# A change to a kernel

A Trainium2 kernel in raw Bass. Each change is traced through the code before it is run; then its result is given, and at the end why.

## The inputs

The reference program's inputs, by name, type and shape:

~~~text
x: float32 [4, 256, 256]
ctx_1024: float32 [4, 4096, 256]
L0_xattn_Wq: float32 [256, 256]
L0_xattn_bq: float32 [256]
L0_xattn_Wk: float32 [256, 256]
L0_xattn_bk: float32 [256]
L0_xattn_Wv: float32 [256, 256]
L0_xattn_bv: float32 [256]
L0_xattn_Wh: float32 [256, 256]
L0_xattn_bh: float32 [256]
L0_attn_Wqkv: float32 [256, 768]
L0_attn_bqkv: float32 [768]
L0_attn_Wout: float32 [256, 256]
L0_attn_bout: float32 [256]
L0_attn_omega: float32 [2, 16, 16, 32]
L0_attn_quad_nodes: float32 [2]
L0_attn_quad_weights: float32 [2]
L0_ffn_w_gate: int32 [768, 256]
L0_ffn_w_up: int32 [768, 256]
L0_ffn_w_down: int32 [256, 768]
~~~

## The kernel

This version passes the check below. Parts that the changes do not touch are left out, as marked.

~~~python
import concourse.bass as bass
from concourse import mybir
from contextlib import ExitStack
FP32 = mybir.dt.float32
FP32R = mybir.dt.float32r
BF16 = mybir.dt.bfloat16
INT32 = mybir.dt.int32
ALU = mybir.AluOpType
ACT = mybir.ActivationFunctionType
AX = mybir.AxisListType
B, S, D = 4, 256, 256
T = 4096
H = 16
DH = D // H
P = 128
CI = D // P
ST = S // P
CH = 512
NCH = T // CH
TT = CH // P
GH = 4
G = H // GH
STEPS = TT * G
PAIRS = TT // 2
QUAD = 2 * 2
M, R = 32, 2
F = R * M
HID = 768
HB = HID // P
EPS = 1e-5
QUANT = 1.0 / 127.0
KEY_PART = (0, 0, 1)
QUERY_PART = (0, 1, 0)
SLOTS = len(KEY_PART)
HALF = H // CI
ROWS = P // 2
SHIFT = 2 * HALF
LAG = 2
NPROB = 4
AHEAD = 5
BANKS_ALONE = 4
SAMPLE = 64
DEN_LEAST, DEN_MOST = 2.0 ** -40, 2.0 ** 40
VALUE_SLOTS = {3: 0, 5: 1}
KEY_SLOTS = {9: 0, 13: 1}
SPLIT_SLOT = 15
SETUP_PASS = 5
UNITS = {0: ("k", 0, 0), 1: ("k", 0, 1), 4: ("k", 1, 0), 5: ("k", 1, 1),
         8: ("v", 0, 0), 10: ("v", 1, 0), 12: ("v", 2, 0), 13: ("v", 3, 0)}
VECTOR_ONLY = ("ln0", "kbd", "qcopy", "qcopy0", "fullmax", "o", "ss0", "ss1", "norm0", "norm1",
               *(f"gate{k}" for k in range(HB)))
HEAD = ["ln0", "ln0T", "q", "kbd", "max0", "max1", "max2", "max3", "maxT"]
HEAD_GENERAL = ["ln0", "ln0T", "q", "qcopy0", "fullmax", "maxT", "qcopy"]
LINEAR = ["feat1", "A0", "A1", "feat2", "A2", "A3", "pv0", "feat3", "A4", "A5", "feat4", "A6", "A7", "pv1", "feat5",
          "A8", "A9", "feat6", "A10", "A11", "pv2", "feat7", "A12", "A13", "A14", "A15", "pv3"]
LINEAR_AT = [QUAD * quad + place for quad in range(10, 22)
             for place in ((2, 3) if quad % QUAD == 0 else (0, 1, 2) if quad % QUAD == 3 else (0, 1))]
AT = {"o": 1, "oT0": 3, "oT1": 4, "yT": 19, "wh": 20, "ln1T": 24, "qk0": 25, "ss0": 25, "qk1": 26, "ss1": 26, "v": 28,
      "norm0": 34, "qkT0": 35, "norm1": 36, "qkT1": 36, "feat0": 37, **dict(zip(LINEAR, LINEAR_AT)),
      "o2T0": 88, "o2T1": 89, "y2T": 92, "wout": 93, "ln2T": 98, "gu0": 99, "gate0": 100, "gu1": 101, "gate1": 104,
      "gu2": 105, "gate2": 108, "gu3": 109, "gate3": 114, "gu4": 115, "gate4": 116, "gu5": 117, "gate5": 120,
      "down": 121}
TAIL = list(AT)
HEAD_AT = {"ln0": 94, "ln0T": 102, "q": 106, "kbd": 110, "max0": 112, "max1": 114, "max2": 116, "max3": 118,
           "maxT": 122}
WARM = {"yT": 18, "ln1T": 10, "qkT0": 15, "qkT1": 11, "y2T": 3, "ln2T": 10, "gu0": 3, "down": 5}
NORMALISED = TAIL.index("oT1") + 1
FEATS = [f"feat{p}" for p in range(H // 2)]
GATES = [f"gu{k}" for k in range(HB)]
ACT_BEHIND = {**{n: 1 - AT[n] % 2 for n in FEATS}, **{n: 1 - AT[n] % 2 for n in GATES}}
NEEDS = {"maxT": "max3", "oT0": "o", "oT1": "o", "qk1": "ln1T", "v": "ln1T", "qkT0": "norm0", "qkT1": "norm1",
# ... lines 72 to 75 left out
class Signals(dict):
    NAMES = ("ctx_in", "ctx_split",
# ... lines 78 to 87 left out
    def __init__(self, sem, prefix, head):
        for name in self.NAMES:
            self[name] = sem(prefix + name)
        self["k_stacked"] = [sem(prefix + "k_stacked0"), sem(prefix + "k_stacked1")]
        self.stages = {
            "product": ([n for n in head if n not in VECTOR_ONLY], [n for n in TAIL if n not in VECTOR_ONLY]),
            "operand": (head, TAIL),
            "powered": (["ln0"], ["wh", "norm0", "norm1", "wout"]),
            "acted": ([], FEATS + GATES), "kfeat": ([], [f"A{h}" for h in range(H)]),
        }
    def at(self, kind, clock, name):
        heads, tails, is_tail = clock
        per_head, per_tail = self.stages[kind]
        total = (per_tail if is_tail else per_head).index(name) + 1
        if per_head:
            total = heads * len(per_head) + total
        if per_tail:
            total = tails * len(per_tail) + total
        return total
    def bank(self, clock, name):
        return self.stages["product"][clock[2]].index(name)
    def ready(self, clock, name, banks):
        stages, products = self.stages["operand"][clock[2]], self.stages["product"][clock[2]]
        i, k = stages.index(name), products.index(name)
        need = NEEDS.get(name)
        i = stages.index(need) if need in stages else i - 1
        if k >= banks:
            i = max(i, stages.index(products[k - banks]))
        return self.at("operand", clock, stages[i])
class Interleaved(Signals):
    def __init__(self, sem, prefix):
        super().__init__(sem, prefix, HEAD)
        self.order = [(0, n) for n in HEAD]
        for b in range(B):
            self.order += [(tail, n) for step in range(BS) for tail, n in stages_of(b, step)]
        self.order += [(B - 1, n) for n in TAIL]
        self.rank = {}
        for kind, (per_head, per_tail) in self.stages.items():
            members = [s for s in self.order if s[1] in per_head or s[1] in per_tail]
            self.rank[kind] = {s: i + 1 for i, s in enumerate(members)}
    def at(self, kind, clock, name):
        return self.rank[kind][(clock[1] if clock[2] else clock[0], name)]
    def ready(self, clock, name, banks):
        batch = clock[1] if clock[2] else clock[0]
        mine = TAIL if clock[2] else HEAD
        need = NEEDS.get(name) or mine[mine.index(name) - 1]
        least = self.rank["operand"][(batch, need)]
        products = [s for s in self.order if s in self.rank["product"]]
        k = products.index((batch, name))
        if banks == 1 and k:
            least = max(least, self.rank["operand"][products[k - 1]])
        elif self.bank(clock, name) >= banks:
            least = max(least, self.rank["operand"][products[k - banks]])
        return least
BS = NCH * STEPS
STACKED = 16 * SLOTS * CI
Q_STACKED = 16 * SLOTS * CI
def stages_of(b, step):
    tails = [(b - 1, n) for n in TAIL if b and AT[n] == step]
    heads = [(b + 1, n) for n in HEAD if b + 1 < B and HEAD_AT[n] == step]
    return tails + heads
def perceiver(nc, x, ctxT, wqT, bq, wkT, bk, wvT, bv, whT, bh, wqkv, bqkv, wout, bout,
              omega, nodes, weights, wgT, wuT, wdT, out):
    ctx = ExitStack()
    with ctx:
        def sb(name, shape, dt=FP32):
            return ctx.enter_context(nc.sbuf_tensor(name, shape, dt))
        def sem(name):
            return ctx.enter_context(nc.semaphore(name))
        def scratch(name, shape, dt):
            return nc.dram_tensor(name, shape, dt, kind="Internal").ap()
# ... lines 159 to 163 left out
        wq_sb, wh_sb, wout_sb = sb("wq_sb", [P, CI, D]), sb("wh_sb", [P, CI, D]), sb("wout_sb", [P, CI, D])
        wqkv_sb = sb("wqkv_sb", [P, CI, 3 * D])
# ... lines 166 to 172 left out
        bqkv_sb = sb("bqkv_sb", [P, 3 * D])
        node, weight = sb("node", [P, 1]), sb("weight", [P, 1])
        node_neg, clip_most, clip_least = sb("node_neg", [P, 1]), sb("clip_most", [P, 1]), sb("clip_least", [P, 1])
        node_amp = sb("node_amp", [P, R])
        half_mask = sb("half_mask", [P, 2])
        head_mask = sb("head_mask", [P, H // 2])
        half_power, root_power = sb("half_power", [P, ST, 2 * H]), sb("root_power", [P, R])
        ident = sb("ident", [P, P])
        ident_heads = sb("ident_heads", [P, DH, HALF])[:, :, :]
        causal = sb("causal", [P, 3 * P])
        ctx_raw = sb("ctx_raw", [P, CI, CH])
        ctx_hi = [sb(f"ctx_hi{i}", [P, CI, CH], FP32R) for i in range(2)]
        ctx_lo = [sb(f"ctx_lo{i}", [P, CI, CH], FP32R) for i in range(2)]
# ... lines 186 to 198 left out
        xs, xn = sb("xs", [P, ST, D]), sb("xn", [P, ST, D])
# ... lines 200 to 202 left out
        veps, rstd = sb("veps", [P, ST]), sb("rstd", [P, ST])
# ... lines 204 to 209 left out
        ss, rnorm = sb("ss", [P, ST, 2 * H]), sb("rnorm", [P, ST, 2 * H])
# ... lines 211 to 217 left out
        hid = flat_amat.rearrange("p (k s) -> p k s", s=S)
        x_parts = [sb("x_hi", [P, CI, S], FP32R)[:, :, :], sb("x_lo", [P, CI, S], FP32R)[:, :, :]]
        gate_e, up = kfeat[:, 0, :, :], kfeat[:, 1, :, :]
        wstage = feat[:, :, :, :].rearrange("p a b c -> p (a b c)")
        wq_rows = kfeat[:, :, :, :].rearrange("p a b c -> p (a b c)")[:, 0:CI * D]
        ps_s = [ctx.enter_context(nc.psum_tensor(f"ps_s{i}", [P, 1024], FP32)) for i in range(2)]
        ps_o = ctx.enter_context(nc.psum_tensor("ps_o", [P, 1024], FP32))
        ps_p = ctx.enter_context(nc.psum_tensor("ps_p", [P, 512], FP32))
        ps_a = ctx.enter_context(nc.psum_tensor("ps_a", [P, 512], FP32))
        wk_in, wq_in, wv_in, b_in, late_in, om_in, i_in, w_ready = (
            sem(n) for n in ("wk_in", "wq_in", "wv_in", "b_in", "late_in", "om_in", "i_in", "w_ready"))
# ... lines 229 to 232 left out
        fast = Interleaved(sem, "f_")
        general = Signals(sem, "g_", HEAD_GENERAL)
        block = ctx.enter_context(nc.Block())
        def looped_passes(eng, body, p0=0):
            body(p0, 0, p0 // 2, True, False)
            with eng.Fori(0, NCH // 2 - 1) as c:
                body(c * 2 + (p0 + 1), 1, c + p0 // 2, False, False)
                body(c * 2 + (p0 + 2), 0, c + (p0 // 2 + 1), False, False)
            body(p0 + NCH - 1, 1, p0 // 2 + NCH // 2 - 1, False, True)
        def bank_of(c, name, clock, alone):
            if not alone or name == "down":
                return ps_a
            k = c.bank(clock, name) % BANKS_ALONE
            return ps_s[k // 2][:, k % 2 * 512:(k % 2 + 1) * 512]
        def head_of(b):
            return (b, b - 1, False)
        def tail_of(b):
            return (b + 2, b, True)
        def stages_at(b, step):
            return [(n, tail_of(of) if n in TAIL else head_of(of)) for of, n in stages_of(b, step)]
        def head_of_step(g, j):
            return j // CI * HALF + CI * g + j % CI
        def head_general(b):
            return (b, b, False)
        def tail_general(b):
            return (b + 1, b, True)
        def wr(a):
            return a.rearrange("(i p) n -> p i n", p=P)
        @block.sync
        def _(sp):
            def reg(value):
                return value if isinstance(value, int) else sp.to_reg(value)
            def address(value):
                return value if isinstance(value, int) else sp.snap(value)
            def wait_all(*pairs):
                pairs = [(s, reg(v)) for s, v in pairs]
                for s, v in pairs:
                    sp.wait_ge(s, v)
            def load_ctx(c, ppb, q):
                b, t0 = address((q // ppb) % B), address((q % NCH) * CH)
                if not (isinstance(q, int) and q == 0):
                    wait_all((c["ctx_split"], q))
                src = ctxT.rearrange("b (i p) t -> p b i t", p=P)
                sp.dma_start(ctx_raw[:, :, :],
                             src[:, bass.ds(b, 1), :, bass.ds(t0, CH)].rearrange("p b i t -> p (b i) t")
                             ).then_inc(c["ctx_in"], 16)
            def write_keys(c, q, par):
                for j in range(CI):
                    wait_all((c["k_out"], q * 2 + (j + (2 if c is general else 1))))
                    sp.dma_start(kscr[par][:, j, :, :].rearrange("i p t -> p i t"),
                                 kparts[:, :, j, :].bitcast(FP32)).then_inc(c["k_written"], 16)
            def stack_keys(c, q, par, used=None):
                wait_all((c["k_written"], q * 32 + 32), *([used] if used else []))
                for j in range(CI):
                    for n in range(SLOTS):
                        row = j * ROWS + SHIFT + n * DH
                        sp.dma_start(kstack[par][row:row + DH, :, :].bitcast(FP32),
                                     kscr[par][KEY_PART[n], j].rearrange("(d h) t -> d h t", d=DH)
                                     ).then_inc(c["k_stacked"][par], 16)
            def load_x(c, b, *waits):
                b = address(b)
                wait_all(*waits)
                sp.dma_start(xs[:, :, :],
                             x[bass.ds(b, 1), :, :].rearrange("b (i p) d -> p (b i) d", p=P)).then_inc(c["x_in"], 16)
            def load_head(c, b, *waits):
                b = address(b)
                wait_all(*waits)
                sp.dma_start(xh[:, :, :],
                             x[bass.ds(b, 1), :, :].rearrange("b (i p) d -> p (b i) d", p=P)).then_inc(c["h_in"], 16)
            def write_queries(c, clock):
                wait_all((c["operand"], c.at("operand", clock, "q")))
                sp.dma_start(qscr.rearrange("i j p s -> p (i j) s"),
                             qparts[:, :, :, :].rearrange("p i j s -> p (i j) s").bitcast(FP32)
                             ).then_inc(c["q_written"], 16)
            def stack_queries(c, heads, into):
                wait_all((c["q_written"], heads * 16 + 16))
                for j in range(CI):
                    for n in range(SLOTS):
                        row = j * ROWS + SHIFT + n * DH
                        sp.dma_start(into[row:row + DH, :, :].bitcast(FP32),
                                     qscr[QUERY_PART[n], j].rearrange("(d h) s -> d h s", d=DH)
                                     ).then_inc(c["q_stacked"], 16)
            def write_output(c, clock):
                wait_all((c["operand"], c.at("operand", clock, "oT1")))
                for t in range(ST):
                    sp.dma_start(oscr[:, t * P:(t + 1) * P, :].rearrange("h s d -> s h d"),
                                 y[:, t, :].rearrange("p (h d) -> p h d", h=H)).then_inc(c["o_written"], 16)
            def regroup_output(c, tails):
                wait_all((c["o_written"], tails * 32 + 32))
                sp.dma_start(y[:, :, :], oscr.rearrange("(t a) (u s) d -> (a u) t (s d)", t=ST, u=S // DH)
                             ).then_inc(c["o_in"], 16)
            def store(c, clock, b):
                b = address(b)
                wait_all((c["operand"], c.at("operand", clock, "down")))
                sp.dma_start(out[bass.ds(b, 1), :, :].rearrange("b (i p) d -> p (b i) d", p=P),
                             y[:, :, :]).then_inc(c["stored"], 16)
            sp.dma_start(wstage[:, 0:CI * D].rearrange("p (i n) -> p i n", i=CI), wr(wkT)).then_inc(wk_in, 16)
            load_ctx(fast, NCH, 0)
            load_head(fast, 0)
            sp.dma_start(b_rows[:, 0:CI], bq).then_inc(b_in, 16)
            sp.dma_start(b_rows[:, CI:2 * CI], bk).then_inc(b_in, 16)
            for t in range(2):
                sp.dma_start(bv_pair[:, t * H:(t + 1) * H, :].rearrange("p h d -> p (h d)"),
                             bv.partition_broadcast(P)).then_inc(b_in, 16)
            sp.dma_start(wq_rows.rearrange("p (i n) -> p i n", i=CI), wr(wqT)).then_inc(wq_in, 16)
            sp.dma_start(wstage[:, CI * D:2 * CI * D].rearrange("p (i n) -> p i n", i=CI), wr(wvT)).then_inc(wv_in, 16)
            load_ctx(fast, NCH, 1)
            write_keys(fast, 0, 0)
            write_queries(fast, head_of(0))
            stack_keys(fast, 0, 0)
            stack_queries(fast, 0, qstacks[0])
            load_ctx(fast, NCH, 2)
            write_keys(fast, 1, 1)
            for b in range(B):
                for p in range(NCH):
                    q = b * NCH + p
                    if p == 0 and b:
                        load_x(fast, b - 1,
                               *([(fast["operand"], fast.at("operand", tail_of(b - 2), "down"))] if b > 1 else []))
                        write_output(fast, tail_of(b - 1))
                    if q + 1 < B * NCH:
                        stack_keys(fast, q + 1, 1 - p % 2, (fast["scores"], q * STEPS) if q else None)
                    if p == 0 and b:
                        regroup_output(fast, b - 1)
                    if q + 3 < B * NCH:
                        load_ctx(fast, NCH, q + 3)
                    if p == 1 and b + 1 < B:
                        load_head(fast, b + 1, (fast["product"], fast.at("product", head_of(b), "ln0T")))
                    if q + 2 < B * NCH:
# ... lines 362 to 374 left out
            with sp.If(sp.value_load(verdict_int[0:1, 0:1]) < 1):
# ... lines 376 to 406 left out
                sp.wait_ge(c["stored"], B * 16 + 16)
                sp.wait_ge(c["k_stacked"][0], (B * NCH + 1) * STACKED)
                sp.wait_ge(c["k_stacked"][1], (B * NCH) * STACKED)
                sp.wait_ge(c["ctx_in"], (2 * B * NCH + 2) * 16)
        @block.tensor
        def _(pe):
# ... lines 413 to 429 left out
            def project_keys(q, j):
                pe.wait_ge(fast["ctx_split"], q + 1)
                if j:
                    pe.wait_ge(fast["k_out"], q * 2 + 1)
                elif q:
                    pe.wait_ge(fast["v_ready"], q * PAIRS)
                for part in range(CI):
                    project(fast, ("k", j, part), q, q % 2)
# ... lines 438 to 451 left out
            def project_free(c, unit, q, vt):
                kind, j, part = unit
                if kind == "k" and part == 0:
                    pe.wait_ge(c["k_out"], q * 2 + (j + 1))
                    if j == 0:
                        pe.wait_ge(c["ctx_split"], q + 1)
                        pe.wait_ge(c["v_ready"], vt + 1)
                elif kind == "v":
                    pe.wait_ge(c["v_ready"], vt + (j + 1))
                    if j == 0:
                        pe.wait_ge(c["k_out"], q * 2 + 3)
            def transpose_blocks(bank, src):
                for i in range(CI):
                    for s in range(ST):
                        last = nc.tensor.transpose(bank[:, i * S + s * P:i * S + (s + 1) * P],
                                                   src[:, s, i * P:(i + 1) * P], ident[:, :])
                return last
            def rows(bank, w, n, col=0):
                for t in range(ST):
                    for k in range(CI):
                        last = mm(bank[:, t * n:(t + 1) * n], xT[:, k, t * P:(t + 1) * P], w[:, k, col:col + n],
                                  start=k == 0, stop=k == CI - 1)
                return last
# ... lines 475 to 546 left out
            def down_part(c, k, bank, clock=None):
                if clock is not None:
                    pe.wait_ge(c["operand"], c.at("operand", clock, f"gate{k}"))
                for t in range(ST):
                    last = mm(bank[:, t * D:(t + 1) * D], hid[:, k, t * P:(t + 1) * P], wd_sb[:, k, :],
                              start=k + t == 0, stop=k == HB - 1, skip_group_check=True)
                return last
            def warm(bank, count):
                for _ in range(count):
                    mm(bank[:, 0:P], ident[:, :], ident[:, :], start=True, stop=True)
            def products(c, names, clock, alone=False):
                for name in names:
                    if alone and c is fast:
                        warm(ps_o, WARM.get(name, 0))
                    if alone and name[:4] == "gate" and name != "gate0":
                        down_part(c, int(name[4:]) - 1, ps_a, clock)
                    if name not in VECTOR_ONLY:
                        stage(c, name, clock, alone)
# ... lines 565 to 578 left out
            def score(c, s, par, queries):
                i, g = s // G, s % G
                for j in (0, 2, 1, 3):
                    half, u = divmod(head_of_step(g, j), HALF)
                    rows = slice(half * ROWS, (half + 1) * ROWS)
                    last = mm(ps_s[s % 2][:, j * S:(j + 1) * S],
                              kstack[par][rows, u, i * P:(i + 1) * P], queries[rows, u, :], start=True, stop=True)
                last.then_inc(c["scores"], 1)
# ... lines 587 to 603 left out
            def fast_scores(b, q, s):
                n = q * STEPS + s
                if n >= LAG:
                    pe.wait_ge(fast["exp_done"], n - LAG + 1)
                score(fast, s, q % 2, qstacks[b % 2])
            def fast_values(n):
                b, q, s = n // BS, n // STEPS, n % STEPS
                if b and n % BS == 0:
                    pe.wait_ge(fast["operand"], fast.at("operand", tail_of(b - 1), "o"))
                value_product(fast, n, s, q % 2, q % NCH == 0, q % NCH == NCH - 1, q * TT + s // G)
            def fast_slot(b, p, s):
                q = b * NCH + p
                if s in VALUE_SLOTS and q + 1 < B * NCH:
                    project_values(q + 1, VALUE_SLOTS[s])
                if s in KEY_SLOTS and q + 2 < B * NCH:
                    project_keys(q + 2, KEY_SLOTS[s])
                for name, clock in stages_at(b, p * STEPS + s):
                    products(fast, [name], clock)
# ... lines 622 to 641 left out
            for b in range(B):
                for p in range(NCH):
                    q = b * NCH + p
                    if p == 0:
                        pe.wait_ge(fast["q_stacked"], (b + 1) * Q_STACKED)
                        pe.wait_ge(fast["operand"], fast.at("operand", head_of(b), "maxT"))
                    if p == 0 and b == 1:
                        pe.wait_ge(late_in, 16 * 15)
                        pe.wait_ge(w_ready, 1)
                    pe.wait_ge(fast["k_stacked"][p % 2], (q // 2 + 1) * STACKED)
                    for s in range(0, STEPS, QUAD):
                        n = q * STEPS + s
# ... lines 654 to 673 left out
            with pe.If(pe.value_load(verdict_int[0:1, 0:1]) < 1):
# ... lines 675 to 681 left out
                with pe.Fori(0, B) as b:
                    products(c, ["ln0T", "q"], head_general(b))
                    def maximum_pass(p, par, half, first, last_chunk):
                        pe.wait_ge(c["k_stacked"][par], (b * NCH + half) * STACKED + STACKED)
                        if first:
                            pe.wait_ge(c["operand"], c.at("operand", head_general(b), "qcopy0"))
                        q, n0 = b * (2 * NCH) + p, b * BS + p * STEPS
                        for s in range(STEPS):
# ... lines 690 to 704 left out
                    def general_attend(p, par, half, first, last_chunk):
                        attend_pass(c, b, b * (2 * NCH) + p, b * BS + (p - NCH) * STEPS,
                                    b * (NCH * TT) + (p - NCH) * TT, b * NCH + half, par, first, last_chunk,
                                    not last_chunk)
                    looped_passes(pe, general_attend, NCH)
                    products(c, TAIL, tail_general(b), True)
        @block.gpsimd
        def _(pool):
            pool.memset(om_sb[:, :, :], 0.0).then_inc(setup_pool, 1)
            pool.memset(ident[:, :], 0.0)
            pool.memset(causal[:, :], 1.0)
            pool.memset(half_power[:, :, :], -0.5)
            pool.memset(root_power[:, :], 0.5).then_inc(setup_pool, 1)
            pool.drain()
            pool.affine_select(out=ident[:, :], in_=ident[:, :], compare_op=ALU.not_equal, fill=1.0,
                               base=0, pattern=[[-1, P]], channel_multiplier=1).then_inc(setup_pool, 1)
            for k in (0, 2):
                blk = causal[:, k * P:(k + 1) * P]
                last = pool.affine_select(out=blk, in_=blk, compare_op=ALU.is_ge, fill=0.0,
                                          base=0, pattern=[[1, P]], channel_multiplier=-1)
            last.then_inc(setup_pool, 1)
            def power(c, name, clock):
                pool.wait_ge(c["variance"], c.at("powered", clock, name))
                if name[:4] == "norm":
                    n = int(name[4:])
                    pool.tensor_tensor(rnorm[:, n, :], ss[:, n, :], half_power[:, n, :], ALU.pow
                                       ).then_inc(c["powered"], 1)
                else:
                    pool.tensor_tensor(rstd[:, :], veps[:, :], half_power[:, :, 0], ALU.pow
                                       ).then_inc(c["powered"], 1)
            power(fast, "ln0", head_of(0))
            pool.wait_ge(setup_dve, 4)
            pool.wait_ge(fast["k_stacked"][1], STACKED)
            for dst, src in ((wh_sb, whT), (wout_sb, wout), (wqkv_sb, wqkv)):
                pool.dma_start(dst[:, :, :], wr(src)).then_inc(late_in, 16)
            for dst, src in ((bh_sb, bh), (bout_sb, bout), (bqkv_sb, bqkv), (node_amp, nodes)):
                pool.dma_start(dst[:, :], src.partition_broadcast(P)).then_inc(late_in, 16)
            for k in range(2 * R):
                r = k % R
                pool.dma_start(node[k * M:(k + 1) * M, :], nodes[r:r + 1].partition_broadcast(M)).then_inc(late_in, 16)
                pool.dma_start(weight[k * M:(k + 1) * M, :], weights[r:r + 1].partition_broadcast(M)).then_inc(late_in, 16)
            for h in range(H):
                row, col = (h % 8) * DH, (h % 2) * F
                pool.dma_start(om_sb[row:row + DH, h // 2, col:col + F],
                             omega[h * DH:(h + 1) * DH, :]).then_inc(om_in, 16)
            pool.dma_start(wg_int, wr(wgT)).then_inc(i_in, 16)
            for k in range(CI):
                pool.dma_start(wu_int[k], wuT[k * P:(k + 1) * P, :]).then_inc(i_in, 16)
            pool.dma_start(wd_sb[:, :, :].bitcast(INT32), wr(wdT)).then_inc(i_in, 16)
            def masked(c, p, clock):
                pool.wait_ge(c["acted"], c.at("acted", clock, f"feat{p}"))
                for k in range(2):
                    pool.tensor_tensor(kfeat[:, p % 2, k, :], feat[:, p % 2, 1, :],
                                       half_mask[:, k:k + 1].to_broadcast([P, S]), ALU.mult
                                       ).then_inc(c["kfeat"], 1)
            def stage(c, name, clock):
                if name in FEATS:
                    masked(c, FEATS.index(name), clock)
                elif name in ("ln0", "wh", "norm0", "norm1", "wout"):
                    power(c, name, clock)
            pool.wait_ge(setup_pow, 1)
            pool.tensor_tensor(node_amp[:, :], node_amp[:, :], root_power[:, :], ALU.pow).then_inc(setup_pow, 1)
            for b in range(B):
                for step in range(BS):
                    for name, clock in stages_at(b, step):
                        stage(fast, name, clock)
            for name in TAIL:
                stage(fast, name, tail_of(B - 1))
            pool.wait_ge(judged, 3)
            with pool.If(pool.value_load(verdict_int[0:1, 0:1]) < 1):
                pool.wait_ge(fast["landed"], 1)
                with pool.Fori(0, B) as b:
                    power(general, "ln0", head_general(b))
# ... lines 778 to 780 left out
        def _(act):
            def probabilities(c, n, s):
                act.wait_ge(c["scores"], n + 1)
                act.wait_ge(c["pv_done"], n + 1)
                nc.scalar.activation(probs[s % NPROB][:, :], ps_s[s % 2][:, :], ACT.Exp,
                                     scale=float(DH) ** -0.5).then_inc(c["exp_done"], 1)
            def stage(c, name, clock, alone=False):
                if name in FEATS:
                    p = FEATS.index(name)
                    act.wait_ge(c["operand"], c.at("operand", clock, name))
                    nc.scalar.activation(feat[:, p % 2, :, :], feat[:, p % 2, :, :], ACT.Exp, bias=node_neg[:, :]
                                         ).then_inc(c["acted"], 1)
                else:
                    k = GATES.index(name)
                    act.wait_ge(c["product"], c.at("product", clock, name))
                    bank = bank_of(c, name, clock, alone)
                    nc.scalar.activation(gate_e[:, k % 2, :], bank[:, 0:S], ACT.Exp, scale=-QUANT)
                    nc.scalar.activation(up[:, k % 2, :], bank[:, S:2 * S], ACT.Copy).then_inc(c["acted"], 1)
            def loop_of_steps(c, b):
                with act.Fori(0, 2) as half:
                    for s in range(BS // 2):
                        probabilities(c, b * BS + half * (BS // 2) + s, s % STEPS)
            act.wait_ge(setup_dve, 2)
# ... lines 804 to 808 left out
            for n in range(B * BS):
                act.wait_ge(fast["scores"], n + 1)
                if n >= AHEAD:
                    act.wait_ge(fast["pv_done"], n - AHEAD + 1)
                nc.scalar.activation(probs[n % AHEAD][:, :], ps_s[n % 2][:, :], ACT.Exp,
                                     scale=float(DH) ** -0.5).then_inc(fast["exp_done"], 1)
                for name in FEATS + GATES:
                    if n >= BS and AT[name] + ACT_BEHIND[name] == n % BS:
# ... lines 817 to 828 left out
        def _(dve):
            v = nc.vector
            def cut(hi, lo, src):
                v.tensor_copy(hi, src)
                dve.drain()
                return v.tensor_tensor(lo, src, hi.bitcast(FP32), ALU.subtract)
            def split_ctx(c, q, par):
                dve.wait_ge(c["ctx_in"], q * 16 + 16)
                cut(ctx_hi[par][:, :, :], ctx_lo[par][:, :, :], ctx_raw[:, :, :]).then_inc(c["ctx_split"], 1)
            def keys_out(c, q, j):
                dve.wait_ge(c["k_proj"], q * 2 + (j + 1))
                if j == 0 and not (isinstance(q, int) and q == 0):
                    dve.wait_ge(c["k_written"], q * 32)
                bias = bk_sb[:, j:j + 1]
                v.tensor_scalar(kparts[:, 0, j, :], ps_p[:, :], bias, None, ALU.add)
                dve.drain()
                v.scalar_tensor_tensor(kparts[:, 1, j, :], ps_p[:, :], bias, kparts[:, 0, j, :].bitcast(FP32),
                                       ALU.add, ALU.subtract).then_inc(c["k_out"], 1)
            def values_out(c, vt, tile, par, steps_before):
                dve.wait_ge(c["v_proj"], vt + (tile + 1))
                if tile == 0 and steps_before is not None:
                    dve.wait_ge(c["pv_done"], steps_before + NPROB)
                v.tensor_tensor(values[par][:, tile, :, 0:DH],
                                ps_p[:, 0:D].rearrange("p (h d) -> p h d", h=H),
                                bv_sb[:, :].rearrange("p (h d) -> p h d", h=H), ALU.add).then_inc(c["v_ready"], 1)
            def fast_values_out(q, pair):
                dve.wait_ge(fast["v_proj"], q * PAIRS + pair + 1)
                if pair == 0 and q >= 2:
                    dve.wait_ge(fast["pv_done"], (q - 1) * STEPS)
                v.tensor_tensor(values[q % 2][:, 2 * pair:2 * pair + 2, :, 0:DH].rearrange("p t h d -> p (t h) d"),
                                ps_p[:, :].rearrange("p (n d) -> p n d", d=DH), bv_pair[:, :, :],
                                ALU.add).then_inc(fast["v_ready"], 1)
            def layernorm(c, name, clock):
                src, dst = (xh, xh) if name == "ln0" else (xs, xn)
# ... lines 863 to 867 left out
                dve.drain()
                v.tensor_scalar(veps[:, :], mv[:, :, 1], EPS, None, ALU.add).then_inc(c["variance"], 1)
                dve.wait_ge(c["powered"], c.at("powered", clock, name))
                for t in range(ST):
                    last = v.tensor_scalar(dst[:, t, :], src[:, t, :], mv[:, t, 0:1], rstd[:, t:t + 1],
                                           ALU.subtract, ALU.mult)
                return last
            def normalise(bank, t, floor):
                heads = bank[:, :].rearrange("p (h c) -> p h c", c=32)
                if floor is None:
                    v.tensor_scalar(den_in[:, 0, :], heads[:, :, DH], DEN_LEAST, DEN_MOST, ALU.max, ALU.min)
                    v.reciprocal(rden[:, :], heads[:, :, DH])
                    dve.drain()
                    v.tensor_tensor(den_in[:, 1, :], den_in[:, 0, :], heads[:, :, DH], ALU.is_equal)
                    dve.drain()
                    v.tensor_reduce(den_ok[:, 1:2], den_in[:, 1, :], AX.X, ALU.min)
                    dve.drain()
                    v.tensor_tensor(den_ok[:, 0:1], den_ok[:, 0:1], den_ok[:, 1:2], ALU.min)
                else:
                    v.tensor_scalar(rden[:, :], heads[:, :, DH], floor, None, ALU.max)
                    dve.drain()
                    v.reciprocal(rden[:, :], rden[:, :])
                    dve.drain()
                    return v.tensor_tensor(y[:, t, :].rearrange("p (h d) -> p h d", d=DH), heads[:, :, 0:DH],
                                           rden[:, :].unsqueeze(2).to_broadcast([P, H, DH]), ALU.mult)
                by_half = bank[:, :].rearrange("p (g a e c) -> p a g e c", a=CI, e=CI, c=32)
                scale = rden[:, :].rearrange("p (g a e) -> p a g e", a=CI, e=CI)
                for a in range(CI):
                    last = v.tensor_tensor(y[:, t, a * P:(a + 1) * P].rearrange("p (g e d) -> p g e d", e=CI, d=DH),
                                           by_half[:, a, :, :, 0:DH],
                                           scale[:, a, :, :].unsqueeze(3).to_broadcast([P, G, CI, DH]), ALU.mult)
                return last
            def both_parts():
                each = neg_max[:, :, :, :, :].rearrange("p t j a h -> p (t j) a h")
                return v.tensor_copy(each[:, :, 1, :], each[:, :, 0, :])
            def stage(c, name, clock, alone=False):
# ... lines 904 to 911 left out
                    v.tensor_tensor(xs[:, :, :], xs[:, :, :], (bh_sb if name == "wh" else bout_sb)[:, :].unsqueeze(1)
                                    .to_broadcast([P, ST, D]), ALU.add)
                    dve.drain()
                if name not in VECTOR_ONLY:
                    bank = bank_of(c, name, clock, alone)
                    dve.wait_ge(c["product"], c.at("product", clock, name))
                if name == "ln0":
                    dve.wait_ge(c["h_in"], clock[0] * 16 + 16)
# ... lines 920 to 977 left out
                        dve.sem_inc(c["operand"], 1)
# ... lines 979 to 998 left out
                elif kind == "ss":
                    sq = feat[:, n, :, :].rearrange("p b s -> p (b s)")
                    v.tensor_tensor(sq, qk[:, n, :], qk[:, n, :], ALU.mult)
                    dve.drain()
                    v.tensor_reduce(ss[:, n, :], sq.rearrange("p (h d) -> p h d", d=DH), AX.X, ALU.add)
                    dve.drain()
                    v.tensor_scalar(ss[:, n, :], ss[:, n, :], 1e-24, None, ALU.max).then_inc(c["variance"], 1)
                    dve.sem_inc(c["operand"], 1)
                    return
                elif kind == "norm":
                    dve.wait_ge(c["powered"], c.at("powered", clock, name))
                    qk3 = qk[:, n, :].rearrange("p (h d) -> p h d", d=DH)
                    last = v.tensor_tensor(qk3, qk3, rnorm[:, n, :].unsqueeze(2).to_broadcast([P, 2 * H, DH]), ALU.mult)
                elif kind == "qkT":
                    last = v.tensor_copy(qkT[:, :, n * P:(n + 1) * P], bank[:, :].rearrange("p (i s) -> p i s", i=4))
                elif kind == "feat":
                    v.tensor_scalar(feat[:, n % 2, :, :].rearrange("p a s -> p (a s)"), bank[:, :],
                                    clip_most[:, :], clip_least[:, :], ALU.min, ALU.max).then_inc(c["operand"], 1)
                    return
                elif kind == "A":
                    last = v.tensor_tensor(amat[:, n % GH, :], bank[:, 0:3 * P], causal[:, :], ALU.mult)
                elif kind == "pv":
                    last = v.tensor_copy(o_sb[:, n, :], bank[:, 0:S])
                elif kind == "gu":
                    dve.wait_ge(c["acted"], c.at("acted", clock, name))
                    last = v.tensor_tensor(hid[:, n, :], up[:, n % 2, :], bank[:, 0:S], ALU.mult)
                elif kind == "gate":
                    e = gate_e[:, n % 2, :]
                    v.tensor_scalar(e, e, 1.0, None, ALU.add)
                    dve.drain()
                    v.reciprocal(e, e)
                    dve.drain()
                    last = v.tensor_tensor(hid[:, n, :], hid[:, n, :], e, ALU.mult)
                elif name == "down":
                    last = v.scalar_tensor_tensor(y[:, :, :], bank[:, :].rearrange("p (t d) -> p t d", t=ST),
                                                  QUANT ** 3, xs[:, :, :], ALU.mult, ALU.add)
                last.then_inc(c["operand"], 1)
            for i in range(2):
                v.memset(values[i][:, :, :, DH:DH + 1], 1.0)
            v.memset(ps_o[:, :], 0.0)
            v.memset(v1[:, :, :, DH:32], 0.0)
            v.memset(half_mask[:, :], 0.0)
# ... lines 1041 to 1049 left out
            def by_dims(rows):
                return rows.rearrange("p (a h d) -> p a d h", h=HALF, d=DH)
            def by_heads(w):
                return w[:, :, :].rearrange("p i (j d h) -> p (i j) d h", j=CI, d=DH)
# ... lines 1054 to 1078 left out
            def setup_tail():
                dve.wait_ge(late_in, 16 * 15)
                v.tensor_scalar(node_amp[:, :], node_amp[:, :], 0.0, 2.0, ALU.max, ALU.mult).then_inc(setup_pow, 1)
                v.tensor_scalar(node_neg[:, :], node[:, :], -1.0, None, ALU.mult)
                v.tensor_scalar(clip_most[:, :], node[:, :], 20.0, None, ALU.add)
                v.tensor_scalar(clip_least[:, :], node[:, :], -20.0, None, ALU.add)
                for k in range(2):
                    v.tensor_scalar(half_mask[k * F:(k + 1) * F, k:k + 1], weight[k * F:(k + 1) * F, :],
                                    0.0, 1.0 / M, ALU.max, ALU.mult)
                dve.wait_ge(setup_pow, 2)
                dve.wait_ge(om_in, 16 * H)
                om = om_sb[:, :, :].rearrange("p h (k r m) -> p (h k) r m", r=R, m=M)
                for r in range(R):
                    v.tensor_scalar(om[:, :, r, :], om[:, :, r, :], node_amp[:, r:r + 1], None, ALU.mult)
                dve.wait_ge(i_in, 16 * (CI + 2))
                v.tensor_copy(wg_r[:, :, :], wg_int)
                for k in range(CI):
                    v.tensor_copy(wu_r[:, k, :], wu_int[k])
                v.tensor_copy(wd_sb[:, :, :], wd_sb[:, :, :].bitcast(INT32))
                dve.drain()
                dve.sem_inc(w_ready, 1)
            def fast_slot(b, p, s):
                q = b * NCH + p
                if b == 0 and p == SETUP_PASS and s == 0:
                    setup_tail()
                if s in VALUE_SLOTS and q + 1 < B * NCH:
                    fast_values_out(q + 1, VALUE_SLOTS[s])
                if s in KEY_SLOTS and q + 2 < B * NCH:
                    keys_out(fast, q + 2, KEY_SLOTS[s])
                for name, clock in stages_at(b, p * STEPS + s):
                    stage(fast, name, clock)
                if s == SPLIT_SLOT and q + 3 < B * NCH:
                    split_ctx(fast, q + 3, 1 - p % 2)
# ... lines 1112 to 1158 left out
                    def general_attend(p, par, half, first, last_chunk):
                        q = b * (2 * NCH) + p
                        for j in range(CI):
                            keys_out(c, q + 1, j)
                        if not last_chunk:
                            for tile in range(TT):
                                values_out(c, b * (NCH * TT) + (p - NCH + 1) * TT, tile, 1 - par,
                                           b * BS + (p - NCH) * STEPS)
                        split_ctx(c, q + 2, par)
# ... lines 1168 to 1170 left out
def kernel(**inputs):
# ... lines 1172 to 1187 left out
    aps = [nc.dram_tensor(k, a.shape, mybir.dt.from_np(a.dtype), kind="ExternalInput").ap()
           for k, a in arrays.items()]
    out = nc.dram_tensor("out", (B, S, D), FP32, kind="ExternalOutput").ap()
# ... lines 1191 to 1194 left out
~~~

## The check

Each version is built for the chip and then run in the instruction-level simulator with its race detector on. The run must end, and the outputs must be finite and agree with the reference within bounds. A version can fail by a data race, a semaphore race, a deadlock, NaN or inf, wrong values, a read of memory that it has not written, or a refusal by the build. The simulator fills memory that was never written with NaN and refuses most reads of bytes that still belong to an earlier tile. The race detector takes semaphore waits and drains, with what follows from them, as order. Queue order serves between TensorE's matmuls and transposes, except in the row-tile case below; on another engine it does not order a compute instruction's write after an earlier compute instruction's read, whatever the distance. It also counts as data races, when nothing orders them, two engines on one PSUM bank and 32-partition quadrant, reads included; two matmuls from different row tiles of one tiling mode into one bank and quadrant; and two Pool instructions in which different Q7 cores both read or both write the same 16 partitions, the cores being counted from each operand's start partition. A wait on an engine's compute instruction covers its earlier compute instructions. Most reads of SBUF or PSUM bytes last written under another tensor's name are refused, padding included.

## Change 1, to the kernel above

~~~diff
--- before.py
+++ after.py
@@ -28,6 +28,7 @@
 HID = 768
 HB = HID // P
 EPS = 1e-5
+ROOT_SEED, ROOT_STEPS = float(0x5F3759DF), 3
 QUANT = 1.0 / 127.0
 KEY_PART = (0, 0, 1)
 QUERY_PART = (0, 1, 0)
@@ -44,7 +45,7 @@
 VALUE_SLOTS = {3: 0, 5: 1}
 KEY_SLOTS = {9: 0, 13: 1}
 SPLIT_SLOT = 15
-SETUP_PASS = 5
+SETUP_STEP = 5 * STEPS + 10
 UNITS = {0: ("k", 0, 0), 1: ("k", 0, 1), 4: ("k", 1, 0), 5: ("k", 1, 1),
          8: ("v", 0, 0), 10: ("v", 1, 0), 12: ("v", 2, 0), 13: ("v", 3, 0)}
 VECTOR_ONLY = ("ln0", "kbd", "qcopy", "qcopy0", "fullmax", "o", "ss0", "ss1", "norm0", "norm1",
@@ -57,8 +58,8 @@
              for place in ((2, 3) if quad % QUAD == 0 else (0, 1, 2) if quad % QUAD == 3 else (0, 1))]
 AT = {"o": 1, "oT0": 3, "oT1": 4, "yT": 19, "wh": 20, "ln1T": 24, "qk0": 25, "ss0": 25, "qk1": 26, "ss1": 26, "v": 28,
       "norm0": 34, "qkT0": 35, "norm1": 36, "qkT1": 36, "feat0": 37, **dict(zip(LINEAR, LINEAR_AT)),
-      "o2T0": 88, "o2T1": 89, "y2T": 92, "wout": 93, "ln2T": 98, "gu0": 99, "gate0": 100, "gu1": 101, "gate1": 104,
-      "gu2": 105, "gate2": 108, "gu3": 109, "gate3": 114, "gu4": 115, "gate4": 116, "gu5": 117, "gate5": 120,
+      "o2T0": 88, "o2T1": 89, "y2T": 91, "wout": 92, "ln2T": 96, "gu0": 99, "gate0": 100, "gu1": 101, "gate1": 104,
+      "gu2": 105, "gate2": 108, "gu3": 109, "gate3": 113, "gu4": 115, "gate4": 116, "gu5": 117, "gate5": 120,
       "down": 121}
 TAIL = list(AT)
 HEAD_AT = {"ln0": 94, "ln0T": 102, "q": 106, "kbd": 110, "max0": 112, "max1": 114, "max2": 116, "max3": 118,
@@ -92,7 +93,7 @@
         self.stages = {
             "product": ([n for n in head if n not in VECTOR_ONLY], [n for n in TAIL if n not in VECTOR_ONLY]),
             "operand": (head, TAIL),
-            "powered": (["ln0"], ["wh", "norm0", "norm1", "wout"]),
+            "powered": (["ln0"], ["wh", "wout"]),
             "acted": ([], FEATS + GATES), "kfeat": ([], [f"A{h}" for h in range(H)]),
         }
     def at(self, kind, clock, name):
@@ -176,7 +177,7 @@
         node_amp = sb("node_amp", [P, R])
         half_mask = sb("half_mask", [P, 2])
         head_mask = sb("head_mask", [P, H // 2])
-        half_power, root_power = sb("half_power", [P, ST, 2 * H]), sb("root_power", [P, R])
+        half_power, root_power = sb("half_power", [P, ST]), sb("root_power", [P, R])
         ident = sb("ident", [P, P])
         ident_heads = sb("ident_heads", [P, DH, HALF])[:, :, :]
         causal = sb("causal", [P, 3 * P])
@@ -346,13 +347,12 @@
             for b in range(B):
                 for p in range(NCH):
                     q = b * NCH + p
+                    if q + 1 < B * NCH:
+                        stack_keys(fast, q + 1, 1 - p % 2, (fast["scores"], q * STEPS) if q else None)
                     if p == 0 and b:
                         load_x(fast, b - 1,
                                *([(fast["operand"], fast.at("operand", tail_of(b - 2), "down"))] if b > 1 else []))
                         write_output(fast, tail_of(b - 1))
-                    if q + 1 < B * NCH:
-                        stack_keys(fast, q + 1, 1 - p % 2, (fast["scores"], q * STEPS) if q else None)
-                    if p == 0 and b:
                         regroup_output(fast, b - 1)
                     if q + 3 < B * NCH:
                         load_ctx(fast, NCH, q + 3)
@@ -713,7 +713,7 @@
             pool.memset(om_sb[:, :, :], 0.0).then_inc(setup_pool, 1)
             pool.memset(ident[:, :], 0.0)
             pool.memset(causal[:, :], 1.0)
-            pool.memset(half_power[:, :, :], -0.5)
+            pool.memset(half_power[:, :], -0.5)
             pool.memset(root_power[:, :], 0.5).then_inc(setup_pool, 1)
             pool.drain()
             pool.affine_select(out=ident[:, :], in_=ident[:, :], compare_op=ALU.not_equal, fill=1.0,
@@ -725,17 +725,11 @@
             last.then_inc(setup_pool, 1)
             def power(c, name, clock):
                 pool.wait_ge(c["variance"], c.at("powered", clock, name))
-                if name[:4] == "norm":
-                    n = int(name[4:])
-                    pool.tensor_tensor(rnorm[:, n, :], ss[:, n, :], half_power[:, n, :], ALU.pow
-                                       ).then_inc(c["powered"], 1)
-                else:
-                    pool.tensor_tensor(rstd[:, :], veps[:, :], half_power[:, :, 0], ALU.pow
-                                       ).then_inc(c["powered"], 1)
+                pool.tensor_tensor(rstd[:, :], veps[:, :], half_power[:, :], ALU.pow).then_inc(c["powered"], 1)
             power(fast, "ln0", head_of(0))
             pool.wait_ge(setup_dve, 4)
             pool.wait_ge(fast["k_stacked"][1], STACKED)
-            for dst, src in ((wh_sb, whT), (wout_sb, wout), (wqkv_sb, wqkv)):
+            for dst, src in ((wh_sb, whT), (wout_sb, wout)):
                 pool.dma_start(dst[:, :, :], wr(src)).then_inc(late_in, 16)
             for dst, src in ((bh_sb, bh), (bout_sb, bout), (bqkv_sb, bqkv), (node_amp, nodes)):
                 pool.dma_start(dst[:, :], src.partition_broadcast(P)).then_inc(late_in, 16)
@@ -743,13 +737,18 @@
                 r = k % R
                 pool.dma_start(node[k * M:(k + 1) * M, :], nodes[r:r + 1].partition_broadcast(M)).then_inc(late_in, 16)
                 pool.dma_start(weight[k * M:(k + 1) * M, :], weights[r:r + 1].partition_broadcast(M)).then_inc(late_in, 16)
+            pool.wait_ge(fast["k_stacked"][0], 2 * STACKED)
+            pool.dma_start(wqkv_sb[:, :, :], wr(wqkv)).then_inc(late_in, 16)
             for h in range(H):
                 row, col = (h % 8) * DH, (h % 2) * F
                 pool.dma_start(om_sb[row:row + DH, h // 2, col:col + F],
                              omega[h * DH:(h + 1) * DH, :]).then_inc(om_in, 16)
+            pool.wait_ge(fast["k_stacked"][1], 2 * STACKED)
             pool.dma_start(wg_int, wr(wgT)).then_inc(i_in, 16)
+            pool.wait_ge(fast["k_stacked"][0], 3 * STACKED)
             for k in range(CI):
                 pool.dma_start(wu_int[k], wuT[k * P:(k + 1) * P, :]).then_inc(i_in, 16)
+            pool.wait_ge(fast["k_stacked"][1], 3 * STACKED)
             pool.dma_start(wd_sb[:, :, :].bitcast(INT32), wr(wdT)).then_inc(i_in, 16)
             def masked(c, p, clock):
                 pool.wait_ge(c["acted"], c.at("acted", clock, f"feat{p}"))
@@ -760,7 +759,7 @@
             def stage(c, name, clock):
                 if name in FEATS:
                     masked(c, FEATS.index(name), clock)
-                elif name in ("ln0", "wh", "norm0", "norm1", "wout"):
+                elif name in ("ln0", "wh", "wout"):
                     power(c, name, clock)
             pool.wait_ge(setup_pow, 1)
             pool.tensor_tensor(node_amp[:, :], node_amp[:, :], root_power[:, :], ALU.pow).then_inc(setup_pow, 1)
@@ -794,7 +793,7 @@
                     k = GATES.index(name)
                     act.wait_ge(c["product"], c.at("product", clock, name))
                     bank = bank_of(c, name, clock, alone)
-                    nc.scalar.activation(gate_e[:, k % 2, :], bank[:, 0:S], ACT.Exp, scale=-QUANT)
+                    nc.scalar.activation(gate_e[:, k % 2, :], bank[:, 0:S], ACT.Tanh, scale=QUANT / 2)
                     nc.scalar.activation(up[:, k % 2, :], bank[:, S:2 * S], ACT.Copy).then_inc(c["acted"], 1)
             def loop_of_steps(c, b):
                 with act.Fori(0, 2) as half:
@@ -872,6 +871,16 @@
                     last = v.tensor_scalar(dst[:, t, :], src[:, t, :], mv[:, t, 0:1], rstd[:, t:t + 1],
                                            ALU.subtract, ALU.mult)
                 return last
+            def inverse_root(r, a, t):
+                v.tensor_scalar(r.bitcast(INT32), a.bitcast(INT32), -0.5, ROOT_SEED, ALU.mult, ALU.add)
+                for _ in range(ROOT_STEPS):
+                    dve.drain()
+                    v.scalar_tensor_tensor(t, a, -0.5, r, ALU.mult, ALU.mult)
+                    dve.drain()
+                    v.tensor_tensor(t, t, r, ALU.mult)
+                    dve.drain()
+                    last = v.scalar_tensor_tensor(r, t, 1.5, r, ALU.add, ALU.mult)
+                return last
             def normalise(bank, t, floor):
                 heads = bank[:, :].rearrange("p (h c) -> p h c", c=32)
                 if floor is None:
@@ -1002,11 +1011,10 @@
                     dve.drain()
                     v.tensor_reduce(ss[:, n, :], sq.rearrange("p (h d) -> p h d", d=DH), AX.X, ALU.add)
                     dve.drain()
-                    v.tensor_scalar(ss[:, n, :], ss[:, n, :], 1e-24, None, ALU.max).then_inc(c["variance"], 1)
-                    dve.sem_inc(c["operand"], 1)
-                    return
+                    v.tensor_scalar(ss[:, n, :], ss[:, n, :], 1e-24, None, ALU.max)
+                    dve.drain()
+                    last = inverse_root(rnorm[:, n, :], ss[:, n, :], sq[:, 0:2 * H])
                 elif kind == "norm":
-                    dve.wait_ge(c["powered"], c.at("powered", clock, name))
                     qk3 = qk[:, n, :].rearrange("p (h d) -> p h d", d=DH)
                     last = v.tensor_tensor(qk3, qk3, rnorm[:, n, :].unsqueeze(2).to_broadcast([P, 2 * H, DH]), ALU.mult)
                 elif kind == "qkT":
@@ -1023,15 +1031,11 @@
                     dve.wait_ge(c["acted"], c.at("acted", clock, name))
                     last = v.tensor_tensor(hid[:, n, :], up[:, n % 2, :], bank[:, 0:S], ALU.mult)
                 elif kind == "gate":
-                    e = gate_e[:, n % 2, :]
-                    v.tensor_scalar(e, e, 1.0, None, ALU.add)
-                    dve.drain()
-                    v.reciprocal(e, e)
-                    dve.drain()
-                    last = v.tensor_tensor(hid[:, n, :], hid[:, n, :], e, ALU.mult)
+                    last = v.scalar_tensor_tensor(hid[:, n, :], gate_e[:, n % 2, :], 1.0, hid[:, n, :],
+                                                  ALU.add, ALU.mult)
                 elif name == "down":
                     last = v.scalar_tensor_tensor(y[:, :, :], bank[:, :].rearrange("p (t d) -> p t d", t=ST),
-                                                  QUANT ** 3, xs[:, :, :], ALU.mult, ALU.add)
+                                                  QUANT ** 3 / 2, xs[:, :, :], ALU.mult, ALU.add)
                 last.then_inc(c["operand"], 1)
             for i in range(2):
                 v.memset(values[i][:, :, :, DH:DH + 1], 1.0)
@@ -1099,7 +1103,7 @@
                 dve.sem_inc(w_ready, 1)
             def fast_slot(b, p, s):
                 q = b * NCH + p
-                if b == 0 and p == SETUP_PASS and s == 0:
+                if q * STEPS + s == SETUP_STEP:
                     setup_tail()
                 if s in VALUE_SLOTS and q + 1 < B * NCH:
                     fast_values_out(q + 1, VALUE_SLOTS[s])
~~~

### Trace

1. The diff, hunk by hunk.
 - Constants: `ROOT_SEED`, `ROOT_STEPS`; `SETUP_STEP` = 5·16+10 = 90; `AT` moves y2T to 91, wout to 92, ln2T to 96, gate3 to 113.
 - `powered` loses norm0 and norm1; `half_power` becomes [P, ST], in the allocation and the memset.
 - SP: `stack_keys` goes ahead of `load_x`, `write_output` and `regroup_output`.
 - Pool: `power` handles layernorms only; the `wqkv` load moves; four new `k_stacked` waits; `stage` loses the norms.
 - ACT: gate becomes Tanh into `gate_e`.
 - DVE: `inverse_root` on `rnorm`, `ss` and `sq`; the `ss` and `norm` branches; a one-instruction gate on `hid`; the `down` factor; the `SETUP_STEP` test.

2. `late_in` count. Before: 3 weights, 4 broadcasts, 8 small loads = 15. After: 2+4+8 and then `wqkv` = 15. `late_in, 16 * 15` therefore still needs every load. `i_in` keeps 1+2+1 = 4 = CI+2, and `om_in` keeps 16.

3. Can the Pool waits close a cycle with DVE? The last, `k_stacked[1] >= 3*STACKED`, needs chunks 1, 3 and 5. Chunk 5 is stacked in SP iteration q=4, after scores 64 and after `keys_out` of q=5, which DVE runs in pass 3. DVE stops in `setup_tail` only at step 90, in pass 5. Nothing required lies behind step 90. Pool's next batch work is ln0 at step 94, after `setup_pow` from step 90. No cycle.

4. Could those waits be met by mixed increments? Stacking chunk 4 waits for scores 48, so PE has finished pass 2 and had waited for `k_stacked[0]` at 2·STACKED. Chunk 5 waits for scores 64, after PE's pass-3 wait. Chunk 6 waits for scores 80 and chunk 7 for 96, in the same way. Each threshold is filled by completed groups only.

5. SP order at p=0, b=1, q=8: `stack_keys(9)` needs k_written 320 and scores 128. The keys of chunk 9 were written in iteration 7, and scores 128 ends pass 7. `write_output` then waits for oT1 at step 4. At b=2, `load_x` still waits for down of the tail before. Chunk 9 overwrites `kstack[1]`, last used by chunk 7, which scores 128 covers. No new edge points backwards.

6. The `powered` ranks. DVE now increments `variance` once each for ln0, wh and wout, because the `ss` branch lost its increment. Pool answers once for the same names. A general tail counts two and a head one on both sides. `rstd`, `veps` and `half_power` are all [P, 2]. wout at 92 still precedes ln0 at 94. The counts agree.

7. `AT` remains ascending: 89, 91, 92, 96, 99, then 109, 113, 115. PE, DVE and Pool use the same order. y2T, wout and ln2T wait through `ready` on earlier operands, and the single bank waits on the preceding product. ACT uses only feat and gu times, which are unchanged. gate_e slot 1 is reused by gu5 at 117, behind gate3 at 113. No deadlock appears.

8. `inverse_root` arithmetic. The VectorE page of the Trainium skill says integer operands are converted to fp32, so seed = 0x5F3759DF − bits/2 rounds by tens of units in a 23-bit mantissa, which is harmless. t = −0.5·a·r, then t·r, then (t+1.5)·r is the right iteration. Three steps take about 3% error to fp32 noise. The floor of 1e-24 keeps a positive and its bits valid. The operands are SBUF [P, 32], 4-byte and aligned.

9. Hazards inside it. A drain precedes the seed, and one stands between every writer and reader of r and t. t is `sq[:, 0:32]`, the same feat slice, written by the square and already reduced behind a drain. feat0 later overwrites it after a product wait that depends on norm operands, hence on the earlier DVE work.

10. Removed wait: does norm0 read `rnorm[:, 0, :]` without order? ss1 stands between ss0 and norm0 in `TAIL` and contains drains, so yes, it is ordered. For norm1, DVE first handles qkT0, whose product waits for operand norm0, which follows ss1 in the queue. `dve.wait_ge(c["product"]...)` closes it, in the last tail too.

11. Gate mathematics: g·u·(1+tanh(g/2))/2 equals silu(g)·u. The scale `QUANT / 2` and the factor `QUANT ** 3 / 2` agree. The ScalarE page of the Trainium skill places tanh with exp in one set. `scalar_tensor_tensor` gives (gate_e+1)·hid from SBUF operands.

12. Gate order. gu_k writes `hid[:, n, :]`; gate_k reads it. The two removed drains stood between them. For gu1/gate1 the ln0T product at 102 waits on operand gu1. For gu2, gu3 and gu5 the products q, max0 and max3 do the same. For gu0 at 99 and gate0 at 100, and gu4 at 115 and gate4 at 116, no printed instruction intervenes, and in the final tail every pair is adjacent. The VectorE page of the Trainium skill warns that a same-engine read after write needs an order.

13. Is that a certain race? The opening lines of `stage` (904 to 911) are left out. qk0 and ss0 stand at the same step 25: ss0's first instruction multiplies `qk[:, n, :]`, with no printed drain or product wait between. That version passes, so some unprinted line orders a vector-only stage behind the stage before it. Whether that line also serves gate, or sits in the qk branch, is not visible. The gate hazard remains open rather than proved.

14. The `gate_e` read is ordered: gu waits on `acted` before gate. The later ACT rewrite follows gate's operand through the product. The in-place write to `hid` reaches PE by operand.

15. Weighing. Counts, arithmetic, the Pool waits and the SP order all close. The riskiest access is gate's read of `hid` directly after gu; the only support is the ordering that qk0 and ss0 show must exist in `stage`. The forecast leans narrowly to a pass, with a data race on `hid` as the alternative.

Verdict before the run: it passes the check (chance of passing: 56 in 100).

### Result

The version passed the check. It also gave the right result on a Trainium2 chip.

## Why change 1 passed

A near version deadlocked:

~~~text
DeadlockException: Deadlock detected!
simulate(): machine quiescent with 55 timeline(s) still parked — deadlock:
  core 0 I-11004: parked on SemWait { wait: SyncWait { sync_type: semaphore, id: 111, ant_name: Some("setup_pow"), wait_mode: sem_ge_imm, wait_value: Some(1), wait_reg: None }, receive_overhead_ns: 35 }
  core 0 I-11508: parked on SemWait { wait: SyncWait { sync_type: semaphore, id: 121, ant_name: Some("f_scores"), wait_mode: sem_ge_imm, wait_value: Some(103), wait_reg: None }, receive_overhead_ns: 4 }
[cut]
~~~

From that version to this one:

~~~diff
--- before.py
+++ after.py
@@ -46,5 +46,5 @@
 KEY_SLOTS = {9: 0, 13: 1}
 SPLIT_SLOT = 15
-SETUP_PASS = 6
+SETUP_STEP = 5 * STEPS + 10
 UNITS = {0: ("k", 0, 0), 1: ("k", 0, 1), 4: ("k", 1, 0), 5: ("k", 1, 1),
          8: ("v", 0, 0), 10: ("v", 1, 0), 12: ("v", 2, 0), 13: ("v", 3, 0)}
@@ -1104,5 +1104,5 @@
             def fast_slot(b, p, s):
                 q = b * NCH + p
-                if b == 0 and p == SETUP_PASS and s == 0:
+                if q * STEPS + s == SETUP_STEP:
                     setup_tail()
                 if s in VALUE_SLOTS and q + 1 < B * NCH:
~~~

The fragile place is the step at which DVE runs `setup_tail()`. Pool stands at `pool.wait_ge(setup_pow, 1)` before its batch loop, and the first increment of `setup_pow` comes from `setup_tail()`. The batch loop is where Pool answers layernorm "ln0" of batch 1. `HEAD_AT` puts that at step 94, and there DVE runs `dve.wait_ge(c["powered"], ...)`.

So `setup_tail()` must come before that "ln0" in DVE's queue, at step 94 at the latest, since `fast_slot` runs it ahead of the stages of its step. `SETUP_STEP = 5 * STEPS + 10` is 90 and keeps that.

The near version's `SETUP_PASS = 6` with `s == 0` is step 96. DVE would reach "ln0" at 94 first and wait for a Pool that waits for DVE's step 96. The message names `setup_pow` with wait value 1, which is Pool's line. `f_scores` at 103 is likely ACT's wait for n = 102; PE needs DVE again close by: the second value pair of chunk 7 falls at step 101, likely held until DVE's step 99, and "ln0T" at step 102 needs the "ln0" operand. Which of the two stopped PE is not printed. The message does not print DVE's own wait.

The rule comes from the code: each queue runs in order, and the two waits formed a cycle. The other side also holds. The last new Pool wait needs chunk 5, whose keys come out in pass 3, before step 90.

The trace in hindsight. Step 3 decided it: "Pool's next batch work is ln0 at step 94, after `setup_pow` from step 90" is the order that the near version broke with 96. Recounted: 15 `late_in`, 4 `i_in`, `k_written` 320, scores 48, 64, 80, 96 and 128; all stand. Step 12 is short in one place: it excepts the final tail alone, but batch 2's tail, run at b = 3, has no head stages beside it either, so its gu and gate pairs are adjacent too. 

Steps 12 and 13 left gate's read of `hid` after gu open, resting on the unprinted start of `stage`. The pass shows that the detector reported no race there, gu0/gate0 and gu4/gate4 included; no printed line shows what orders it. Step 15 ranked this doubt above the setup step, the place where a near version failed. The chip run gave the right result.

To carry over. When one-time setup is moved inside an engine's in-order step loop, compare its new step with the first step at which that engine waits on another engine held back by that setup; check also that the loads it waits for need nothing behind it.
